# A change to a kernel

A Trainium2 kernel in Tile. Each change is traced through the code before it is run; then its result is given, and at the end why.

## The inputs

From the reference program:

~~~python
kernel_name = 'mk_sandwich_d2_jaxref_r8_966fe1'
~~~

The reference program's inputs, by name, type and shape:

~~~text
L0_attn_hidden_states: float32 [2, 512, 512]
L0_attn_W_in: float32 [2048, 512]
L0_attn_conv_w: float32 [1024, 4]
L0_attn_conv_b: float32 [1024]
L0_attn_W_x: float32 [64, 1024]
L0_attn_W_dt: float32 [1024, 32]
L0_attn_b_dt: float32 [1024]
L0_attn_A_log: float32 [1024, 16]
L0_attn_D: float32 [1024]
L0_attn_W_out: float32 [512, 1024]
L0_ffn_gate_qweight: int32 [64, 1376]
L0_ffn_gate_scales: float16 [4, 1376]
L0_ffn_gate_zeros: int32 [4, 172]
L0_ffn_up_qweight: int32 [64, 1376]
L0_ffn_up_scales: float16 [4, 1376]
L0_ffn_up_zeros: int32 [4, 172]
L0_ffn_down_qweight: int32 [172, 512]
L0_ffn_down_scales: float16 [11, 512]
L0_ffn_down_zeros: int32 [11, 64]
L1_attn_Wq: float32 [512, 16, 32]
L1_attn_bq: float32 [16, 32]
L1_attn_Wk: float32 [512, 16, 1]
L1_attn_bk: float32 [16, 1]
L1_attn_Wv: float32 [512, 16, 1]
L1_attn_bv: float32 [16, 1]
L1_ffn_gate_w: float32 [512, 8]
L1_ffn_up_w: float32 [512, 1024]
L1_ffn_down_w: float32 [1024, 512]
L1_ffn_fc1_w: float32 [512, 256]
L1_ffn_fc2_w: float32 [256, 512]
L1_ffn_expert_w: float32 [256, 256]
L1_ffn_ln_gamma: float32 [512]
L1_ffn_ln_beta: float32 [512]
~~~

## The kernel

This version passes the check below.

~~~python
from contextlib import ExitStack
import concourse.bass as bass
import concourse.tile as tile
from concourse import mybir
from concourse.bass import ts
from concourse.masks import make_identity
from concourse._compat import with_exitstack
F32 = mybir.dt.float32
F32R = mybir.dt.float32r
F16 = mybir.dt.float16
I32 = mybir.dt.int32
AF = mybir.ActivationFunctionType
ALU = mybir.AluOpType
AX = mybir.AxisListType
PSUM = bass.MemoryType.PSUM
DRAM = bass.MemoryType.DRAM
P = 128
B = 2
S = 512
H = 512
KH = H // P
TU = 256
TT = TU // P
NU = B * S // TU
UB = S // TU
TB = S // P
HIST = 4
NW = HIST + TU
D_IN = 1024
NCH = D_IN // P
N_ST = 16
R_DT = 32
N_SSM = R_DT + 2 * N_ST
KCONV = 4
NQ = NCH // 2
NG = 4
TG = P // NG
NGR = N_ST // NG
NRUN = TU // TG
K_DT = 3 * R_DT + 2
INTER = 1376
PACK = 8
IC = [min(P, INTER - i * P) for i in range((INTER + P - 1) // P)]
NP = (len(IC) + 1) // 2
SPLIT = 6
HD = 16
NH = 32
INT, LAT, NE = 1024, 256, 8
N2 = 30
WS = 1024
def side_by_side(*runs):
    live = [[g, n, 0] for g, n in runs]
    while live:
        r = min(live, key=lambda r: r[2] / r[1])
        try:
            next(r[0])
            r[2] += 1
        except StopIteration:
            live.remove(r)
@with_exitstack
def tile_sandwich(
    ctx, tc, x_in, W_inT, chan, W_xT, W_dtT, b_dt, W_outT,
    gate_q, gate_s, gate_z, up_q, up_s, up_z, down_q, down_s, down_z,
    Wq, bq, Wk, bk, Wv, bv,
    gate_w, up_w, down_w, fc1_w, fc2_w, expert_wT, ln_gamma, ln_beta, out,
):
    nc = tc.nc
    def pool(scope, name, bufs=1, space=None):
        kw = {"space": space} if space is not None else {"reuse_waits": "tile"}
        return scope.enter_context(tc.tile_pool(name=name, bufs=bufs, **kw))
    def f32(ap):
        return ap.bitcast(F32)
    const = pool(ctx, "const")
    xpool = pool(ctx, "xres")
    stat = pool(ctx, "stat", 2)
    tmp = pool(ctx, "tmp", 7)
    seq = pool(ctx, "seq")
    dram = pool(ctx, "dram", 1, DRAM)
    ps_da = pool(ctx, "psda", 1, PSUM)
    ps_ht = pool(ctx, "psht", 2, PSUM)
    ps_y = pool(ctx, "psy", 1, PSUM)
    ps_mm = pool(ctx, "psmm", 3, PSUM)
    def t2k(name, dt=F32):
        return tmp.tile([P, 512], dt, tag="t2k", name=name)
    def mm(name):
        return ps_mm.tile([P, 512], F32, tag="mm", name=name)
    def mm3(ps, ops):
        n = len(ops)
        for i, (lh, ll, rh, rl) in enumerate(ops):
            nc.tensor.matmul(ps, lh, rh, start=(i == 0), stop=False)
            nc.tensor.matmul(ps, lh, rl, start=False, stop=False)
            nc.tensor.matmul(ps, ll, rh, start=False, stop=(i == n - 1))
    ident = const.tile([P, P], F32, name="ident")
    make_identity(nc, ident)
    mhalf = const.tile([P, 8], F32, name="mhalf")
    nc.gpsimd.memset(mhalf, -0.5)
    phalf = const.tile([P, TB], F32, name="phalf")
    nc.gpsimd.memset(phalf, 0.5)
    place = const.tile([P, TG], F32, name="place")
    nc.vector.tensor_reduce(place, ident.rearrange("p (t n) -> p t n", n=NG), AX.X, ALU.add)
    x = []
    for t in range(B * S // P):
        xt = xpool.tile([P, H], F32, tag=f"x{t}", name=f"x{t}")
        nc.sync.dma_start(out=xt, in_=x_in[ts(t, P), :])
        x.append(xt)
    NCP = KCONV + 2 + N_ST
    ch = const.tile([P, NCH, NCP], F32, name="ch")
    nc.gpsimd.dma_start(out=ch, in_=chan)
    wx = const.tile([P, NCH, N_SSM], F32, name="wx")
    nc.gpsimd.dma_start(out=wx, in_=W_xT.rearrange("(c p) r -> p c r", p=P))
    def moments(srcs, name):
        mv = stat.tile([P, len(srcs), 2], F32, tag=f"mv{len(srcs)}", name=f"mv_{name}", bufs=6)
        for i, s in enumerate(srcs):
            st = stat.tile([P, 6], F32, tag="st", name=f"st_{name}_{i}", bufs=6)
            nc.vector.bn_stats(st, s)
            nc.vector.bn_aggr(mv[:, i, :], st)
        return mv
    def scale_shift(mv, name):
        n = mv.shape[1]
        rs = stat.tile([P, n], F32, tag=f"rs{n}", name=f"rs_{name}", bufs=6)
        nc.vector.tensor_scalar(rs, mv[:, :, 1], 1e-5, None, ALU.add)
        nc.gpsimd.tensor_tensor(rs, rs, mhalf[:, :n], ALU.pow)
        nm = stat.tile([P, n], F32, tag=f"nm{n}", name=f"nm_{name}", bufs=6)
        nc.vector.scalar_tensor_tensor(nm, mv[:, :, 0], -1.0, rs, ALU.mult, ALU.mult)
        return rs, nm
    def normed_T(xs, xh, xl, c0, name):
        for g in range(0, len(xs), 2):
            rs, nm = scale_shift(moments(xs[g : g + 2], f"{name}_{g}"), f"{name}_{g}")
            for j in range(2):
                i = g + j
                xn = t2k(f"xn_{name}_{i}")
                nc.scalar.activation(
                    xn, xs[i], AF.Identity, bias=nm[:, j : j + 1], scale=rs[:, j : j + 1]
                )
                tp = mm(f"tp_{name}_{i}")
                for kc in range(KH):
                    nc.tensor.transpose(tp[:, ts(kc, P)], xn[:, ts(kc, P)], ident)
                tv = tp.rearrange("p (k t) -> p k t", k=KH)
                cols = slice(c0 + i * P, c0 + (i + 1) * P)
                nc.scalar.copy(xh[:, :, cols], tv)
                nc.vector.tensor_sub(xl[:, :, cols], tv, f32(xh[:, :, cols]))
    def add_normed(xt, src, rs, nm, i, name):
        ln = t2k(f"ln_{name}_{i}")
        nc.scalar.activation(ln, src, AF.Identity, bias=nm[:, i : i + 1], scale=rs[:, i : i + 1])
        nc.gpsimd.tensor_add(xt, xt, ln)
    A = const.tile([P, NCH, N_ST], F32, name="A")
    nc.scalar.activation(A, ch[:, :, KCONV + 2 :], AF.Exp)
    nc.vector.tensor_scalar(A, A, -1.0, None, ALU.mult)
    diagD = const.tile([P, NCH, P], F32, name="diagD")
    hD = const.tile([P, NCH], F32, name="hD")
    nc.vector.tensor_scalar(hD, ch[:, :, KCONV + 1], 0.5, None, ALU.mult)
    for c in range(NCH):
        nc.scalar.activation(diagD[:, c, :], ident, AF.Copy, scale=hD[:, c : c + 1])
    wdt = const.tile([K_DT, D_IN], F32R, name="wdt")
    part = const.tile([P, 2], F32, name="part")
    nc.gpsimd.memset(part[:, 0:1], 1.0)
    nc.gpsimd.memset(part[64:, 0:1], 0.0)
    nc.gpsimd.memset(part[96:97, 0:1], 1.0)
    nc.vector.tensor_scalar(part[:, 1:2], part[:, 0:1], -1.0, 1.0, ALU.mult, ALU.add)
    def prep_dt():
        for i in range(2):
            cs = ts(i, 512)
            wf = t2k(f"wdtf{i}")
            for r in range(3):
                nc.sync.dma_start(out=wf[r * R_DT : (r + 1) * R_DT, :], in_=W_dtT[:, cs])
            for r in range(2):
                nc.sync.dma_start(out=wf[96 + r : 97 + r, :], in_=b_dt[cs].unsqueeze(0))
            w_ = wf[:K_DT, :]
            hi = t2k(f"wdth{i}", F32R)[:K_DT, :]
            nc.vector.tensor_copy(hi, w_)
            nc.vector.tensor_sub(w_, w_, f32(hi))
            nc.vector.tensor_scalar(w_, w_, part[:K_DT, 1:2], None, ALU.mult)
            nc.vector.scalar_tensor_tensor(
                wdt[:, cs], f32(hi), part[:K_DT, 0:1], w_, ALU.mult, ALU.add
            )
    das = []
    for i in range(2):
        da = ps_da.tile([P, 2, TU], F32, tag=f"da{i}", name=f"da{i}")
        nc.vector.memset(da[:, :, 0:1], 0.0)
        das.append(da)
    da_i = [0]
    u_dram, g_dram, z_dram = {}, {}, {}
    hist, xT, u0 = {}, {}, []
    def p0x(k, w, wip):
        first = k * TU % S == 0
        xh = wip.tile([P, KH, NW], F32R, tag="pxh", name=f"pxh{k}")
        xl = wip.tile([P, KH, NW], F32R, tag="pxl", name=f"pxl{k}")
        xT[k] = (xh, xl)
        normed_T(x[k * TT : (k + 1) * TT], xh, xl, HIST, f"m{k}")
        if first:
            for t_ in (xh, xl):
                nc.gpsimd.memset(f32(t_[:, :, 0:HIST]), 0.0)
        else:
            for t_, h_ in zip((xh, xl), hist[k - 1]):
                nc.gpsimd.tensor_copy(t_[:, :, 0:HIST], f32(h_))
        if (k + 1) * TU % S:
            hist[k] = []
            for t_, nm in ((xh, "h"), (xl, "l")):
                h_ = wip.tile([P, KH, HIST], F32R, tag=f"hist{nm}", name=f"hist{nm}{k}")
                nc.gpsimd.tensor_copy(h_, f32(t_[:, :, TU : TU + HIST]))
                hist[k].append(h_)
        yield
        u_dram[k] = []
        for j in range(NQ):
            cv = t2k(f"cv{k}_{j}")
            for i in range(2):
                c = 2 * j + i
                ps = mm(f"px{k}_{c}")
                wh, wl = w["x"][j]
                mm3(
                    ps[:, :NW],
                    [
                        (wh[:, q, ts(i, P)], wl[:, q, ts(i, P)], xh[:, q, :], xl[:, q, :])
                        for q in range(KH)
                    ],
                )
                o = cv[:, ts(i, TU)]
                nc.scalar.activation(
                    o, ps[:, 1 : 1 + TU], AF.Identity,
                    bias=ch[:, c, KCONV : KCONV + 1], scale=ch[:, c, 0:1],
                )
                for q in range(1, KCONV):
                    nc.vector.scalar_tensor_tensor(
                        o, ps[:, 1 + q : 1 + q + TU], ch[:, c, q : q + 1], o, ALU.mult, ALU.add
                    )
                yield
            th = t2k(f"cth{k}_{j}")
            nc.scalar.activation(th, cv, AF.Tanh, scale=0.5)
            u = seq.tile([P, 512], F32, tag="u", name=f"u{k}_{j}", bufs=4)
            nc.vector.scalar_tensor_tensor(u, th, 1.0, cv, ALU.add, ALU.mult)
            ud = dram.tile([P, 512], F32, tag=f"ud{k}_{j}", name=f"ud{k}_{j}")
            nc.sync.dma_start(out=ud, in_=u)
            u_dram[k].append(ud)
            if k == 0:
                u0.append(u)
            yield
    def p0g(k, w):
        xh, xl = xT[k]
        g_dram[k] = []
        for h in range(2):
            gd = dram.tile([P, TT, 512], F32, tag=f"gd{k}_{h}", name=f"gd{k}_{h}")
            for i in range(TT):
                ps = mm(f"pg{k}_{i}_{h}")
                wh, wl = w["g"][h]
                cols = slice(HIST + i * P, HIST + (i + 1) * P)
                mm3(
                    ps,
                    [(xh[:, q, cols], xl[:, q, cols], wh[:, q, :], wl[:, q, :]) for q in range(KH)],
                )
                th = t2k(f"gth{k}_{i}_{h}")
                nc.scalar.activation(th, ps, AF.Tanh, scale=0.5)
                nc.vector.scalar_tensor_tensor(th, th, 1.0, ps, ALU.add, ALU.mult)
                nc.sync.dma_start(out=gd[:, i, :], in_=th)
                yield
            g_dram[k].append(gd)
    cx = {}
    def load_u(k, q, name):
        u = seq.tile([P, 512], F32, tag="u", name=f"{name}{k}_{q}", bufs=4)
        nc.sync.dma_start(out=u, in_=u_dram[k][q])
        return u
    def p0b(k):
        us = u0 if k == 0 else [load_u(k, q, "ub") for q in range(NQ)]
        uv = [u.rearrange("p (c t) -> p c t", c=2) for u in us]
        ps = mm(f"psm{k}")
        for i in range(TT):
            for c in range(NCH):
                nc.tensor.matmul(
                    ps[:, ts(i, N_SSM)], uv[c // 2][:, c % 2, ts(i, P)], wx[:, c, :],
                    start=(c == 0), stop=(c == NCH - 1),
                )
        sm = stat.tile([P, TT, N_SSM], F32, tag="sm", name=f"sm{k}")
        nc.scalar.activation(
            sm, ps[:, : TT * N_SSM].rearrange("p (i r) -> p i r", i=TT), AF.Copy, scale=0.5
        )
        sq = stat.tile([P, TT, N_SSM], F32, tag="sq", name=f"sq{k}", bufs=1)
        nc.gpsimd.tensor_mul(sq, sm, sm)
        ss = stat.tile([P, 3, TT], F32, tag="ss", name=f"ss{k}")
        parts = [(0, R_DT), (R_DT, R_DT + N_ST), (R_DT + N_ST, N_SSM)]
        for j, (lo, hi) in enumerate(parts):
            nc.vector.tensor_reduce(ss[:, j, :], sq[:, :, lo:hi], AX.X, ALU.add)
            nc.vector.tensor_scalar(ss[:, j, :], ss[:, j, :], 1.0 / (hi - lo), 1e-6, ALU.mult, ALU.add)
        sf = ss.rearrange("p j i -> p (j i)")
        nc.gpsimd.tensor_tensor(sf, sf, mhalf[:, : 3 * TT], ALU.pow)
        for j, (lo, hi) in enumerate(parts):
            nc.gpsimd.tensor_mul(
                sm[:, :, lo:hi], sm[:, :, lo:hi],
                ss[:, j, :].unsqueeze(2).to_broadcast([P, TT, hi - lo]),
            )
        yield
        bd = dram.tile([2 * NGR, TU, NG], F32, tag=f"bd{k}", name=f"bd{k}")
        for i in range(TT):
            nc.sync.dma_start(
                out=bd[:, ts(i, P), :].rearrange("g t n -> t g n"),
                in_=sm[:, i, R_DT:].rearrange("p (g n) -> p g n", n=NG),
            )
        cr = stat.tile([NGR * NRUN, P], F32, tag="cr", name=f"cr{k}", bufs=1)
        nc.sync.dma_start(
            out=cr, in_=bd[NGR:].rearrange("g (j t) n -> (g j) (t n)", t=TG)
        )
        tc_ = mm(f"cT{k}")
        nc.tensor.transpose(tc_[:, : NGR * NRUN], cr, ident[: NGR * NRUN, : NGR * NRUN])
        cp = stat.tile([P, NGR, NRUN], F32, tag="cp", name=f"cp{k}")
        nc.scalar.copy(cp, tc_[:, : NGR * NRUN].rearrange("p (g j) -> p g j", g=NGR))
        ts3 = stat.tile([P, TT, K_DT], F32R, tag="ts3", name=f"ts3_{k}", bufs=1)
        nc.gpsimd.memset(f32(ts3[:, :, 96:K_DT]), 1.0)
        nc.vector.tensor_copy(ts3[:, :, 0:R_DT], sm[:, :, 0:R_DT])
        nc.vector.tensor_sub(ts3[:, :, R_DT : 2 * R_DT], sm[:, :, 0:R_DT], f32(ts3[:, :, 0:R_DT]))
        nc.vector.tensor_copy(ts3[:, :, 2 * R_DT : 3 * R_DT], f32(ts3[:, :, 0:R_DT]))
        tt_ = mm(f"tsT{k}")
        for i in range(TT):
            nc.tensor.transpose(tt_[:K_DT, ts(i, P)], f32(ts3[:, i, :]), ident)
        tsT = stat.tile([K_DT, TU], F32R, tag="tsT", name=f"tsT{k}")
        nc.scalar.copy(tsT, tt_[:K_DT, :TU])
        cx[k] = {"dt": [], "du": [], "cp": cp, "bd": bd, "tsT": tsT}
        yield
    def p0dt(k, q):
        u = u0[q] if k == 0 else load_u(k, q, "ud")
        ps = mm(f"pv{k}_{q}")
        for i in range(2):
            nc.tensor.matmul(
                ps[:, ts(i, TU)], wdt[:, ts(2 * q + i, P)], cx[k]["tsT"], start=True, stop=True
            )
        e = t2k(f"e{k}_{q}")
        nc.scalar.activation(e, ps, AF.Abs)
        nc.scalar.activation(e, e, AF.Exp, scale=-1.0)
        lg = t2k(f"lg{k}_{q}")
        nc.scalar.activation(lg, e, AF.Ln, bias=1.0)
        dt = seq.tile([P, 2, TU], F32, tag="dt", name=f"dt{k}_{q}", bufs=4)
        df = dt.rearrange("p c t -> p (c t)")
        nc.vector.scalar_tensor_tensor(df, ps, 0.0, lg, ALU.max, ALU.add)
        nc.vector.tensor_scalar(lg, e, 1.0, 1.0, ALU.add, ALU.subtract)
        nc.gpsimd.tensor_sub(e, e, lg)
        nc.gpsimd.tensor_add(df, df, e)
        du = seq.tile([P, 2, TU], F32, tag="du", name=f"du{k}_{q}", bufs=4)
        nc.vector.scalar_tensor_tensor(
            du.rearrange("p c t -> p (c t)"), u, 0.5, df, ALU.mult, ALU.mult
        )
        cx[k]["dt"].append(dt)
        cx[k]["du"].append(du)
    carry = {}
    def scan(k):
        s = cx[k]
        first = k * TU % S == 0
        last = (k + 1) * TU % S == 0
        z_dram[k] = []
        if not last:
            carry[k] = seq.tile([P, NCH, N_ST], F32, tag="carry", name=f"carry{k}")
        if not first:
            ek = seq.tile([P, NCH, N_ST], F32, tag="ek", name=f"ek{k}")
        brs, csts = [], []
        for g in range(NGR):
            br = seq.tile([P, TU, NG], F32, tag="br", name=f"br{k}_{g}", bufs=4)
            nc.sync.dma_start(out=br, in_=s["bd"][g].partition_broadcast(P))
            brs.append(br)
            cst = seq.tile([P, NRUN, TG], F32, tag="cst", name=f"cst{k}_{g}", bufs=5)
            sh = [P, NRUN, TG]
            nc.gpsimd.tensor_mul(
                cst, place.unsqueeze(1).to_broadcast(sh), s["cp"][:, g, :].unsqueeze(2).to_broadcast(sh)
            )
            csts.append(cst)
        for q in range(NQ):
            dt, du = s["dt"][q], s["du"][q]
            cs = slice(2 * q, 2 * q + 2)
            u = load_u(k, q, "uy")
            y = ps_y.tile([P, TT, 2 * P], F32, tag="y", name=f"y{k}_{q}")
            for i in range(TT):
                for c in range(2):
                    nc.tensor.matmul(
                        y[:, i, ts(c, P)], u[:, c * TU + i * P : c * TU + (i + 1) * P],
                        diagD[:, 2 * q + c, :], start=(i == 0 and c == 0), stop=False,
                        skip_group_check=True,
                    )
            if not first:
                eq = ek[:, cs, :]
                nc.gpsimd.tensor_mul(eq, A[:, cs, :], dt[:, :, 0:1].to_broadcast([P, 2, N_ST]))
                nc.scalar.activation(eq, eq, AF.Exp)
                nc.gpsimd.tensor_mul(eq, eq, carry[k - 1][:, cs, :])
            for g in range(NGR):
                ns = slice(g * NG, (g + 1) * NG)
                bx = seq.tile([P, 2, TU, NG], F32, tag="bx", name=f"bx{k}_{q}_{g}", bufs=2)
                for c in range(2):
                    nc.gpsimd.tensor_mul(
                        bx[:, c], du[:, c, :].unsqueeze(2).to_broadcast([P, TU, NG]), brs[g]
                    )
                if not first:
                    nc.gpsimd.tensor_add(bx[:, :, 0, :], bx[:, :, 0, :], ek[:, cs, ns])
                for n in range(NG):
                    da = das[da_i[0] % 2]
                    da_i[0] += 1
                    for c in range(2):
                        nc.scalar.activation(
                            da[:, c, 1:], dt[:, c, 1:], AF.Exp,
                            scale=A[:, 2 * q + c, g * NG + n : g * NG + n + 1],
                        )
                    flat = bx[:, :, :, n].rearrange("p c t -> p (c t)")
                    nc.vector.tensor_tensor_scan(
                        flat, da.rearrange("p c t -> p (c t)"), flat, 0.0, ALU.mult, ALU.add
                    )
                yield
                if not last:
                    nc.gpsimd.tensor_copy(carry[k][:, cs, ns], bx[:, :, TU - 1, :])
                for i in range(TT):
                    hxs = []
                    for j in range(2):
                        ht = ps_ht.tile([P, 2, 2 * P], F32, tag="ht", name=f"ht{k}_{q}_{g}_{i}_{j}")
                        for r in range(2):
                            t0 = i * P + (2 * j + r) * TG
                            for c in range(2):
                                nc.tensor.transpose(
                                    ht[:, r, ts(c, P)],
                                    bx[:, c, t0 : t0 + TG, :].rearrange("p t n -> p (t n)"), ident,
                                )
                        hx = seq.tile([P, 2, 2 * P], F32, tag="hx", name=f"hx{k}_{q}_{g}_{i}_{j}", bufs=2)
                        nc.scalar.copy(hx, ht)
                        hxs.append(hx)
                    for j in range(2):
                        for r in range(2):
                            b = 2 * j + r
                            nc.tensor.matmul(
                                y[b * TG : (b + 1) * TG, i, :], csts[g][:, i * (P // TG) + b, :],
                                hxs[j][:, r, :], start=False,
                                stop=(g == NGR - 1 and i == TT - 1),
                                skip_group_check=True,
                            )
                yield
            gt = t2k(f"g{k}_{q}")
            gv = gt.rearrange("p (i d) -> p i d", i=TT)
            nc.sync.dma_start(out=gv, in_=g_dram[k][q // 2][:, :, ts(q % 2, 2 * P)])
            nc.vector.tensor_mul(gv, gv, y)
            zd = dram.tile([P, 512], F32, tag=f"zd{k}_{q}", name=f"zd{k}_{q}")
            nc.sync.dma_start(out=zd, in_=gt)
            z_dram[k].append(zd)
            if k + 1 < NU:
                p0dt(k + 1, q)
            yield
    chunks = {}
    def split_to_dram(key, i, src, st, eng):
        if i == 0:
            chunks[key] = [
                dram.tile([P, WS], F32, tag=f"{nm}_{key}", name=f"{nm}_{key}") for nm in "hl"
            ]
        hi = st.tile([P, 512], F32R, tag="phi", name=f"phi_{key}_{i}", bufs=2)
        nc.scalar.copy(hi, src)
        eng.tensor_sub(src, src, f32(hi))
        for d, t_ in zip(chunks[key], (f32(hi), src)):
            nc.sync.dma_start(out=d[:, ts(i, 512)], in_=t_)
    def prep(st):
        def plain(key, part):
            for i in range(2):
                w = st.tile([P, 512], F32, tag="pw", name=f"pw_{key}_{i}")
                src, k = part(i)
                nc.sync.dma_start(out=w.rearrange("p (k n) -> p k n", k=k), in_=src)
                split_to_dram(key, i, w, st, nc.gpsimd)
                yield
        def rows(key, W, k0):
            return plain(key, lambda i: (
                W[(k0 + i) * P : (k0 + i + 1) * P, :].rearrange("(k p) n -> p k n", p=P), 1,
            ))
        def cols(key, W, c0):
            return plain(key, lambda i: (
                W[i * 2 * P : (i + 1) * 2 * P, c0 : c0 + 256].rearrange("(k p) n -> p k n", p=P), 2,
            ))
        for j in range(4):
            yield from rows(f"wo{j}", W_outT, 2 * j)
        shift = st.tile([P, 1], I32, tag="shift", name="shift", bufs=1)
        nc.gpsimd.iota(shift, pattern=[[0, 1]], base=0, channel_multiplier=4)
        nc.vector.tensor_scalar(shift, shift, 28, None, ALU.bitwise_and)
        zd = {}
        for nm, zr in (("g", gate_z), ("u", up_z), ("d", down_z)):
            ng, nz = zr.shape
            r = ng * nz // 8
            zi = st.tile([r, 8], I32, tag="zi", name=f"zi_{nm}")
            nc.sync.dma_start(
                out=zi, in_=zr.rearrange("g n -> (g n)").rearrange("(r w) -> r w", w=8)
            )
            zu = st.tile([r, 8, PACK], I32, tag="zu", name=f"zu_{nm}")
            for j in range(PACK):
                nc.vector.tensor_scalar(
                    zu[:, :, j], zi, 4 * j, 15, ALU.logical_shift_right, ALU.bitwise_and
                )
            zf = st.tile([r, 8, PACK], F16, tag="zf", name=f"zf_{nm}")
            nc.vector.tensor_scalar(zf, zu, 1.0, None, ALU.add)
            z = dram.tile([ng, nz * PACK], F16, tag=f"z_{nm}", name=f"z_{nm}")
            nc.sync.dma_start(
                out=z.rearrange("g n -> (g n)").rearrange("(r w) -> r w", r=r),
                in_=zf.rearrange("r w e -> r (w e)"),
            )
            zd[nm] = z
            yield
        def gptq(key, qw, sc, z, g0, ng, c0, w):
            cs = slice(c0, c0 + w)
            n = WS // ng
            hg = ng // 2
            total = qw.shape[0] * PACK
            for i in range(2):
                q = st.tile([P, hg, n], I32, tag="pw", name=f"q_{key}_{i}")
                s = st.tile([P, hg, n], F16, tag="s", name=f"s_{key}_{i}", bufs=2)
                zz = st.tile([P, hg, n], F16, tag="z", name=f"z_{key}_{i}", bufs=2)
                wf = f32(q)
                gs = [g0 + i * hg + g for g in range(hg)]
                rows = [max(0, min(P, total - g * P)) for g in gs]
                if w < n or min(rows) < P:
                    nc.gpsimd.memset(q, 0)
                    nc.gpsimd.memset(s, 0.0)
                    nc.gpsimd.memset(zz, 0.0)
                for g, r in zip(range(hg), rows):
                    if r:
                        r0 = gs[g] * P // PACK
                        nc.sync.dma_start(
                            out=q[:r, g, :w],
                            in_=qw[r0 : r0 + r // PACK, cs].unsqueeze(1).to_broadcast([r // PACK, PACK, w]),
                        )
                if rows[0]:
                    g1 = gs[0] + sum(r > 0 for r in rows)
                    nc.sync.dma_start(out=s[:, :, :w], in_=sc[gs[0] : g1, cs].partition_broadcast(P))
                    nc.sync.dma_start(out=zz[:, :, :w], in_=z[gs[0] : g1, cs].partition_broadcast(P))
                nc.vector.tensor_scalar(
                    q, q, shift, 15, ALU.logical_shift_right, ALU.bitwise_and
                )
                nc.vector.tensor_tensor(wf, q, zz, ALU.subtract)
                nc.vector.tensor_mul(wf, wf, s)
                split_to_dram(key, i, wf.rearrange("p g n -> p (g n)"), st, nc.vector)
                yield
        for j in range(NP):
            w = sum(IC[2 * j : 2 * j + 2])
            yield from gptq(f"fg{j}", gate_q, gate_s, zd["g"], 0, KH, 256 * j, w)
            yield from gptq(f"fu{j}", up_q, up_s, zd["u"], 0, KH, 256 * j, w)
        for j in range(NP):
            yield from gptq(f"fd{j}", down_q, down_s, zd["d"], 2 * j, 2, 0, H)
        for j in range(4):
            yield from cols(f"lu{j}", up_w, 256 * j)
        yield from cols("f1", fc1_w, 0)
        wex = t2k("wex").rearrange("p (k m) -> p k m", k=LAT // P)
        nc.sync.dma_start(out=wex, in_=expert_wT.rearrange("(k p) m -> p k m", p=P))
        wf2 = []
        for q in range(LAT // P):
            t_ = t2k(f"wf2_{q}")
            nc.sync.dma_start(out=t_, in_=fc2_w[ts(q, P), :])
            wf2.append(t_)
        for i in range(LAT // P):
            ps = mm(f"pw2_{i}")
            for q in range(LAT // P):
                nc.tensor.matmul(
                    ps, wex[:, q, ts(i, P)], wf2[q], start=(q == 0), stop=(q == LAT // P - 1)
                )
            w2 = st.tile([P, 512], F32, tag="pw", name=f"w2_{i}")
            nc.vector.tensor_copy(w2, ps)
            split_to_dram("f2", i, w2, st, nc.gpsimd)
            yield
        for j in range(4):
            yield from rows(f"ld{j}", down_w, 2 * j)
    w48 = [const.tile([P, KH, 3 * HD], F32R, name=f"w48{i}") for i in "hl"]
    wgt = [const.tile([P, KH, NE], F32R, name=f"wgt{i}") for i in "hl"]
    b48 = const.tile([P, 3 * HD], F32, name="b48")
    def prep_small(st):
        wf = t2k("w48f")[:, : KH * 3 * HD].rearrange("p (k d) -> p k d", k=KH)
        nc.sync.dma_start(out=wf[:, :, HD : 2 * HD], in_=Wk.rearrange("(k p) d -> p k d", p=P))
        nc.sync.dma_start(out=wf[:, :, 2 * HD :], in_=Wv.rearrange("(k p) d -> p k d", p=P))
        bqt = t2k("bqt").rearrange("p (d h) -> p d h", d=HD)
        nc.sync.dma_start(out=bqt, in_=bq.partition_broadcast(P))
        nc.sync.dma_start(out=b48[:, HD : 2 * HD], in_=bk.partition_broadcast(P))
        nc.sync.dma_start(out=b48[:, 2 * HD :], in_=bv.partition_broadcast(P))
        for q in range(KH):
            wq = t2k(f"wq{q}").rearrange("p (d h) -> p d h", d=HD)
            nc.sync.dma_start(out=wq, in_=Wq[ts(q, P)])
            nc.vector.tensor_reduce(wf[:, q, 0:HD], wq, AX.X, ALU.add)
        nc.vector.tensor_reduce(b48[:, 0:HD], bqt, AX.X, ALU.add)
        yield
        gf = st.tile([P, KH, NE], F32, tag="gf", name="gf", bufs=1)
        nc.sync.dma_start(out=gf, in_=gate_w.rearrange("(k p) e -> p k e", p=P))
        for (hi, lo), f in ((w48, wf), (wgt, gf)):
            nc.vector.tensor_copy(hi, f)
            nc.vector.tensor_sub(lo, f, f32(hi))
        yield
    class Mem:
        def __init__(self, st, n, wide=True, spare=False):
            self.st, self.n, self.wide, self.spare, self.i = st, n, wide, spare, 0
        def weights(self, shape, name):
            self.i += 1
            if self.spare and self.i % 2:
                t_ = seq.tile([P, 2] + shape[1:], F32R, tag="bx", name=f"ws_{name}", bufs=2)
                return t_[:, 0], t_[:, 1]
            pl, tag, bufs = (seq, "br", 4) if self.spare else (self.st, "ws", 8)
            return [pl.tile(shape, F32R, tag=tag, name=f"ws{i}_{name}", bufs=bufs) for i in "hl"]
        def pair(self, name):
            if self.spare:
                return [
                    seq.tile([P, 512], F32R, tag=tag, name=f"{name}{i}", bufs=4)
                    for i, tag in (("h", "u"), ("l", "dt"))
                ]
            return [self.st.tile([P, 512], F32R, tag="pr", name=f"{name}{i}", bufs=14) for i in "hl"]
        def wide_pair(self, name):
            if self.wide:
                return [
                    self.st.tile([P, KH, self.n], F32R, tag=f"x{i}", name=f"x{i}_{name}") for i in "hl"
                ]
            tag = "xl" if self.spare else "xh"
            t_ = self.st.tile([P, 2, KH, self.n], F32R, tag=tag, name=f"x_{name}")
            return t_[:, 0], t_[:, 1]
        def row(self, name):
            pl, tag, bufs = (seq, "hx", 2) if self.spare else (self.st, "half", 4)
            return pl.tile([P, H], F32, tag=tag, name=name, bufs=bufs)
        def row16(self, name):
            pl, tag, bufs = (seq, "cst", 5) if self.spare else (self.st, "pr", 14)
            return pl.tile([P, H], F16, tag=tag, name=name, bufs=bufs)
    def post(us, mem, gam, bet):
        t0 = us[0] * TT
        xs = x[t0 : (us[-1] + 1) * TT]
        nt = len(xs)
        n = nt * P
        per = 512 // n
        b = us[0]
        def load(key, shape):
            r = mem.weights(shape, f"{key}_{b}")
            for d, t_ in zip(chunks[key], r):
                nc.sync.dma_start(
                    out=f32(t_), in_=d.rearrange("p (a b) -> p a b", a=shape[1])
                )
            return r
        def normed(name):
            xh, xl = mem.wide_pair(f"{name}{b}")
            normed_T(xs, xh, xl, 0, f"{name}{b}")
            return xh, xl
        def first(w, i, cnt, m, name):
            wh, wl = w
            ps = mm(name)
            for s_ in range(cnt):
                cs = slice((i + s_) * P, (i + s_) * P + m)
                mm3(
                    ps[:m, ts(s_, n)],
                    [(wh[:, q, cs], wl[:, q, cs], xh[:, q, :], xl[:, q, :]) for q in range(KH)],
                )
            return ps[:m, : cnt * n]
        def inner(hi, lo, cnt, m, e):
            return [(hi[:, ts(s_, n)], lo[:, ts(s_, n)], m, e + s_) for s_ in range(cnt)]
        def second(srcs, ws, i, name):
            ps = mm(name)
            mm3(
                ps,
                [
                    (
                        h[:m, ts(i, P)], l[:m, ts(i, P)],
                        ws[c // 2][0][:m, c % 2, :], ws[c // 2][1][:m, c % 2, :],
                    )
                    for h, l, m, c in srcs
                ],
            )
            return ps
        for k in us:
            srcs = []
            for q in range(NQ):
                z = t2k(f"z{k}_{q}")
                nc.sync.dma_start(out=z, in_=z_dram[k][q])
                tp = mm(f"pz{k}_{q}")
                for c in range(2):
                    for i in range(TT):
                        nc.tensor.transpose(
                            tp[:, c * TU + i * P : c * TU + (i + 1) * P],
                            z[:, i * TU + c * P : i * TU + (c + 1) * P], ident,
                        )
                hi, lo = mem.pair(f"zT{k}_{q}")
                nc.scalar.activation(hi, tp, AF.Copy, scale=0.5)
                nc.vector.scalar_tensor_tensor(lo, tp, 0.5, f32(hi), ALU.mult, ALU.subtract)
                for c in range(2):
                    srcs.append((hi[:, ts(c, TU)], lo[:, ts(c, TU)], P, 2 * q + c))
                yield
            wo = [load(f"wo{j}", [P, 2, H]) for j in range(4)]
            pss = []
            for i in range(TT):
                pss.append(second(srcs, wo, i, f"po{k}_{i}"))
                yield
            rs, nm = scale_shift(moments(pss, f"mo{k}"), f"mo{k}")
            for i in range(TT):
                add_normed(x[k * TT + i], pss[i], rs, nm, i, f"mo{k}")
            yield
        xh, xl = normed("f")
        yield
        its, parts = [], []
        o16s = []
        for j in range(NP):
            wg, wu = load(f"fg{j}", [P, KH, 2 * P]), load(f"fu{j}", [P, KH, 2 * P])
            ms = IC[2 * j : 2 * j + 2]
            for i in range(0, len(ms), per):
                e, m = 2 * j + i, ms[i]
                cnt = min(per, len(ms) - i)
                pg = first(wg, i, cnt, m, f"pfg{b}_{e}")
                yield
                pu = first(wu, i, cnt, m, f"pfu{b}_{e}")
                yield
                th = t2k(f"fth{b}_{e}")[:m, : cnt * n]
                nc.scalar.activation(th, pg, AF.Tanh, scale=0.5)
                nc.vector.scalar_tensor_tensor(th, th, 1.0, pg, ALU.add, ALU.mult)
                nc.vector.scalar_tensor_tensor(th, th, 0.5, pu, ALU.mult, ALU.mult)
                hi, lo = mem.pair(f"it{b}_{e}")
                nc.scalar.copy(hi[:m, : cnt * n], th)
                nc.gpsimd.tensor_sub(lo[:m, : cnt * n], th, f32(hi[:m, : cnt * n]))
                its += inner(hi, lo, cnt, m, e)
                yield
            if 2 * j + 2 == SPLIT or j == NP - 1:
                ws = {c: load(f"fd{c}", [P, 2, H]) for c in sorted({e // 2 for *_, e in its})}
                for i in range(nt):
                    ps = second(its, ws, i, f"fo{b}_{i}_{j}")
                    if j < NP - 1:
                        t_ = mem.row(f"fp{b}_{i}")
                        nc.scalar.copy(t_, ps)
                        parts.append(t_)
                    else:
                        o16 = mem.row16(f"o16_{b}_{i}")
                        nc.vector.tensor_add(o16, parts[i], ps)
                        o16s.append(o16)
                    yield
                its = []
        mv = moments(o16s, f"fo{b}")
        mv16 = stat.tile([P, nt, 2], F16, tag=f"mv16_{nt}", name=f"mv16_{b}")
        nc.vector.tensor_copy(mv16, mv)
        ve = stat.tile([P, nt], F16, tag=f"ve{nt}", name=f"ve{b}")
        nc.vector.tensor_scalar(ve, mv16[:, :, 1], 1.0013580322265625e-05, None, ALU.add)
        sd16 = stat.tile([P, nt], F16, tag=f"sd16_{nt}", name=f"sd16_{b}")
        nc.gpsimd.tensor_tensor(sd16, ve, phalf[:, :nt], ALU.pow)
        rs = stat.tile([P, nt], F32, tag=f"rs16_{nt}", name=f"rs16_{b}")
        nc.vector.reciprocal(rs, sd16)
        for i, o16 in enumerate(o16s):
            nc.vector.tensor_scalar(o16, o16, mv16[:, i, 0:1], None, ALU.subtract)
            nc.vector.tensor_scalar(o16, o16, rs[:, i : i + 1], None, ALU.mult)
            nc.gpsimd.tensor_add(xs[i], xs[i], o16)
        yield
        xh, xl = normed("a")
        yield
        for g in range(0, nt, 2):
            ps = mm(f"pqkv{b}_{g}")
            for i in range(2):
                cols = ts(g + i, P)
                mm3(
                    ps[:, i * 64 : i * 64 + 3 * HD],
                    [(xh[:, q, cols], xl[:, q, cols], w48[0][:, q, :], w48[1][:, q, :]) for q in range(KH)],
                )
            qkv = stat.tile([P, 2, 3 * HD], F32, tag="qkv", name=f"qkv{b}_{g}")
            nc.vector.tensor_add(
                qkv, ps[:, :128].rearrange("p (i d) -> p i d", i=2)[:, :, : 3 * HD],
                b48.unsqueeze(1).to_broadcast([P, 2, 3 * HD]),
            )
            yield
            qv, kv, vv = (qkv[:, :, j * HD : (j + 1) * HD] for j in range(3))
            full = [P, 2, HD, HD]
            ends = stat.tile([P, 2, 2], F32, tag="ends", name=f"ends{b}_{g}")
            nc.vector.tensor_reduce(ends[:, 0, :], kv, AX.X, ALU.max)
            nc.vector.tensor_reduce(ends[:, 1, :], kv, AX.X, ALU.min)
            m2 = stat.tile([P, 2, 2, HD], F32, tag="m2", name=f"m2{b}_{g}")
            for j in range(2):
                nc.vector.tensor_mul(
                    m2[:, j], qv, ends[:, j, :].unsqueeze(2).to_broadcast([P, 2, HD])
                )
            mx = stat.tile([P, 2, HD], F32, tag="mx", name=f"mx{b}_{g}")
            nc.vector.tensor_max(mx, m2[:, 0], m2[:, 1])
            sc = t2k(f"sc{b}_{g}").rearrange("p (i d e) -> p i d e", i=2, d=HD)
            nc.gpsimd.tensor_mul(
                sc, qv.unsqueeze(3).to_broadcast(full), kv.unsqueeze(2).to_broadcast(full)
            )
            nc.vector.tensor_sub(sc, sc, mx.unsqueeze(3).to_broadcast(full))
            nc.scalar.activation(sc, sc, AF.Exp, scale=HD**-0.5)
            den = stat.tile([P, 2, HD], F32, tag="den", name=f"den{b}_{g}")
            nc.vector.tensor_reduce(den, sc, AX.X, ALU.add)
            nc.vector.reciprocal(den, den)
            nc.gpsimd.tensor_mul(sc, sc, vv.unsqueeze(2).to_broadcast(full))
            o = stat.tile([P, 2, HD], F32, tag="ao", name=f"ao{b}_{g}")
            nc.vector.tensor_reduce(o, sc, AX.X, ALU.add)
            nc.vector.tensor_mul(o, o, den)
            rs, nm = scale_shift(moments([o[:, i, :] for i in range(2)], f"ao{b}_{g}"), f"ao{b}_{g}")
            for i in range(2):
                nc.scalar.activation(
                    o[:, i, :], o[:, i, :], AF.Identity, bias=nm[:, i : i + 1], scale=rs[:, i : i + 1]
                )
                xv = xs[g + i].rearrange("p (d h) -> p d h", h=NH)
                nc.gpsimd.tensor_add(xv, xv, o[:, i, :].unsqueeze(2).to_broadcast([P, HD, NH]))
            yield
        xh, xl = normed("l")
        yield
        ps = mm(f"plg{b}")
        for i in range(nt):
            cols = ts(i, P)
            mm3(
                ps[:, i * NE : (i + 1) * NE],
                [(xh[:, q, cols], xl[:, q, cols], wgt[0][:, q, :], wgt[1][:, q, :]) for q in range(KH)],
            )
        lg = stat.tile([P, nt, NE], F32, tag=f"lg{nt}", name=f"lg{b}")
        nc.scalar.copy(lg, ps[:, : nt * NE].rearrange("p (i e) -> p i e", i=nt))
        rw = stat.tile([P, nt], F32, tag=f"rw{nt}", name=f"rw{b}")
        for i in range(nt):
            top = stat.tile([P, 8], F32, tag="top", name=f"top{b}_{i}")
            nc.vector.max(top, lg[:, i, :])
            nc.vector.tensor_add(rw[:, i : i + 1], top[:, 0:1], top[:, 1:2])
        yield
        w = load("f1", [P, KH, 2 * P])
        lat = []
        for i in range(0, 2, per):
            ps = first(w, i, per, P, f"pf1_{b}_{i}")
            hi, lo = mem.pair(f"lat{b}_{i}")
            nc.scalar.copy(hi, ps)
            nc.vector.tensor_sub(lo, ps, f32(hi))
            lat += inner(hi, lo, per, P, i)
            yield
        wf2 = [load("f2", [P, 2, H])]
        os = []
        for i in range(nt):
            ps = second(lat, wf2, i, f"pr{b}_{i}")
            o = mem.row(f"lo{b}_{i}")
            nc.scalar.activation(o, ps, AF.Copy, scale=rw[:, i : i + 1])
            os.append(o)
            yield
        hid = []
        for j in range(4):
            w = load(f"lu{j}", [P, KH, 2 * P])
            for i in range(0, 2, per):
                e = 2 * j + i
                ps = first(w, i, per, P, f"plu{b}_{e}")
                r = t2k(f"hr{b}_{e}")
                nc.scalar.activation(r, ps, AF.Relu)
                nc.vector.scalar_tensor_tensor(r, ps, 0.0, r, ALU.max, ALU.mult)
                hi, lo = mem.pair(f"hid{b}_{e}")
                nc.scalar.copy(hi, r)
                nc.gpsimd.tensor_sub(lo, r, f32(hi))
                hid += inner(hi, lo, per, P, e)
                yield
            if j % 2:
                ws = {c: load(f"ld{c}", [P, 2, H]) for c in (j - 1, j)}
                for i, o in enumerate(os):
                    ps = second(hid, ws, i, f"pd{b}_{i}_{j}")
                    nc.vector.tensor_add(o, o, ps)
                    yield
                hid = []
        for g in range(0, nt, 2):
            og = os[g : g + 2]
            rs, nm = scale_shift(moments(og, f"lo{b}_{g}"), f"lo{b}_{g}")
            for i, o in enumerate(og):
                nc.scalar.activation(o, o, AF.Identity, bias=nm[:, i : i + 1], scale=rs[:, i : i + 1])
                nc.gpsimd.tensor_mul(o, o, gam)
                nc.gpsimd.tensor_add(o, o, bet)
            yield
            rs, nm = scale_shift(moments(og, f"lx{b}_{g}"), f"lx{b}_{g}")
            for i, o in enumerate(og):
                t = t0 + g + i
                add_normed(x[t], o, rs, nm, i, f"lx{b}_{g}")
                nc.sync.dma_start(out=out[ts(t, P), :], in_=x[t])
            yield
    def chain(*gens):
        for g in gens:
            yield from g
    def some(g, n):
        for _ in range(n):
            try:
                next(g)
            except StopIteration:
                return
            yield
    def run(*gens):
        side_by_side((chain(*gens), 1))
    with ExitStack() as early:
        wip = pool(early, "wip")
        st = pool(early, "prep", 3)
        w = {"x": [], "g": []}
        def load_win(e0, parts, name):
            for hi, lo, j in parts:
                for q in range(2):
                    ft = st.tile([P, 2, 256], F32, tag="pw", name=f"{name}{j}_{q}")
                    c0 = e0 + 256 * j
                    nc.sync.dma_start(
                        out=ft,
                        in_=W_inT[2 * q * P : 2 * (q + 1) * P, c0 : c0 + 256].rearrange(
                            "(k p) n -> p k n", p=P
                        ),
                    )
                    ks = slice(2 * q, 2 * q + 2)
                    nc.scalar.copy(hi[:, ks, :], ft)
                    nc.vector.tensor_sub(lo[:, ks, :], ft, f32(hi[:, ks, :]))
        for j in range(NQ):
            w["x"].append([wip.tile([P, KH, 256], F32R, name=f"wix{i}{j}") for i in "hl"])
        for h in range(2):
            w["g"].append([wip.tile([P, KH, 512], F32R, name=f"wig{i}{h}") for i in "hl"])
        load_win(0, [(hi, lo, j) for j, (hi, lo) in enumerate(w["x"])], "wix")
        prep_dt()
        run(p0x(0, w, wip), p0b(0))
        for q in range(NQ):
            p0dt(0, q)
        load_win(
            D_IN,
            [
                (hi[:, :, ts(j, 256)], lo[:, :, ts(j, 256)], 2 * h + j)
                for h, (hi, lo) in enumerate(w["g"]) for j in range(2)
            ],
            "wig",
        )
        pr = chain(prep_small(st), prep(st))
        run(p0g(0, w))
        side_by_side(
            (chain(p0x(1, w, wip), p0b(1)), 11),
            (some(pr, 10), 10),
        )
        side_by_side(
            (scan(0), 36),
            (chain(p0g(1, w), p0x(2, w, wip), p0b(2), p0g(2, w)), 25),
            (some(pr, 40), 40),
        )
        side_by_side(
            (scan(1), 36),
            (chain(p0x(3, w, wip), p0b(3), p0g(3, w)), 20),
            (pr, 40),
        )
    late = ctx.enter_context(ExitStack())
    st = pool(late, "late")
    gam = st.tile([P, H], F32, name="gam")
    nc.sync.dma_start(out=gam, in_=ln_gamma.partition_broadcast(P))
    bet = st.tile([P, H], F32, name="bet")
    nc.sync.dma_start(out=bet, in_=ln_beta.partition_broadcast(P))
    p2 = post([2], Mem(st, TU, wide=False), gam, bet)
    side_by_side(
        (chain(scan(2), scan(3)), 72),
        (chain(post([0, 1], Mem(st, S), gam, bet), some(p2, N2)), 95 + N2),
    )
    side_by_side((post([3], Mem(st, TU, wide=False, spare=True), gam, bet), 60), (p2, 60 - N2))
def kernel(**inputs):
    import numpy as np
    import concourse.bacc as bacc
    from concourse.bass_utils import run_bass_kernel_spmd
    a = {k: np.asarray(v) for k, v in inputs.items()}
    m, f, t, l = "L0_attn_", "L0_ffn_", "L1_attn_", "L1_ffn_"
    def per_channel(v):
        return v.reshape(NCH, P, -1).transpose(1, 0, 2)
    chan = np.concatenate(
        [per_channel(a[m + k]) for k in ("conv_w", "conv_b", "D", "A_log")], axis=2
    )
    given = {
        "x_in": a[m + "hidden_states"].reshape(B * S, H),
        "W_inT": a[m + "W_in"].T,
        "chan": chan,
        "W_xT": a[m + "W_x"].T,
        "W_dtT": a[m + "W_dt"].T,
        "b_dt": a[m + "b_dt"],
        "W_outT": a[m + "W_out"].T,
        "gate_q": a[f + "gate_qweight"], "gate_s": a[f + "gate_scales"], "gate_z": a[f + "gate_zeros"],
        "up_q": a[f + "up_qweight"], "up_s": a[f + "up_scales"], "up_z": a[f + "up_zeros"],
        "down_q": a[f + "down_qweight"], "down_s": a[f + "down_scales"], "down_z": a[f + "down_zeros"],
        "Wq": a[t + "Wq"], "bq": a[t + "bq"],
        "Wk": a[t + "Wk"][:, :, 0], "bk": a[t + "bk"][:, 0],
        "Wv": a[t + "Wv"][:, :, 0], "bv": a[t + "bv"][:, 0],
        "gate_w": a[l + "gate_w"], "up_w": a[l + "up_w"], "down_w": a[l + "down_w"],
        "fc1_w": a[l + "fc1_w"], "fc2_w": a[l + "fc2_w"], "expert_wT": a[l + "expert_w"].T,
        "ln_gamma": a[l + "ln_gamma"], "ln_beta": a[l + "ln_beta"],
    }
    nc = bacc.Bacc("TRN2", target_bir_lowering=False, num_devices=1)
    arrays, args = {}, []
    for name, v in given.items():
        v = np.ascontiguousarray(v)
        arrays[f"in_{name}"] = v
        args.append(
            nc.dram_tensor(f"in_{name}", v.shape, mybir.dt.from_np(v.dtype), kind="ExternalInput").ap()
        )
    args.append(nc.dram_tensor("out_0", (B * S, H), F32, kind="ExternalOutput").ap())
    with tile.TileContext(nc, schedule_with_timeline_sim=True) as tc:
        tile_sandwich(tc, *args)
    r = run_bass_kernel_spmd(nc, [arrays], core_ids=[0])
    return r.results[0]["out_0"].reshape(B, S, H)
~~~

## The check

Each version is built for the chip and then run in the instruction-level simulator with its race detector on. The run must end, and the outputs must be finite and agree with the reference within bounds. A version can fail by a data race, a semaphore race, a deadlock, NaN or inf, wrong values, a read of memory that it has not written, or a refusal by the build. The simulator fills memory that was never written with NaN and refuses most reads of bytes that still belong to an earlier tile. Tile gives a tile its slot at its first write; tiles of one tag take their slots in the order in which the code first writes them, while other ready work may be reordered; a deadlock over slots is found when the kernel is built. The race detector takes semaphore waits and drains, with what follows from them, as order. Queue order serves between TensorE's matmuls and transposes, except in the row-tile case below; on another engine it does not order a compute instruction's write after an earlier compute instruction's read, whatever the distance. It also counts as data races, when nothing orders them, two engines on one PSUM bank and 32-partition quadrant, reads included; two matmuls from different row tiles of one tiling mode into one bank and quadrant; and two Pool instructions in which different Q7 cores both read or both write the same 16 partitions, the cores being counted from each operand's start partition. A wait on an engine's compute instruction covers its earlier compute instructions. Most reads of SBUF or PSUM bytes last written under another tensor's name are refused, padding included.

## Change 1, to the kernel above

~~~diff
--- before.py
+++ after.py
@@ -46,7 +46,7 @@
 HD = 16
 NH = 32
 INT, LAT, NE = 1024, 256, 8
-N2 = 30
+N2 = 60
 WS = 1024
 def side_by_side(*runs):
     live = [[g, n, 0] for g, n in runs]
@@ -916,7 +916,7 @@
         (chain(scan(2), scan(3)), 72),
         (chain(post([0, 1], Mem(st, S), gam, bet), some(p2, N2)), 95 + N2),
     )
-    side_by_side((post([3], Mem(st, TU, wide=False, spare=True), gam, bet), 60), (p2, 60 - N2))
+    side_by_side((post([3], Mem(st, TU, wide=False, spare=True), gam, bet), 60), (p2, max(1, max(1, max(1, max(1, 60 - N2))))))
 def kernel(**inputs):
     import numpy as np
     import concourse.bacc as bacc
~~~

### Trace

1. Hunks in order. Hunk 1: `N2 = 30` becomes 60; it feeds `some(p2, N2)`, the weight `95 + N2`, and the weight `60 - N2`. Hunk 2: the last weight becomes `max(1, ...(60 - N2))`, which is 1. No tile, tag, shape, bank or operand changes; only the order in which Python emits the work of `scan(2)`, `scan(3)`, `post([0, 1])`, `p2` and `post([3])`.

2. Is there a division by zero in `r[2] / r[1]`? 60 - 60 is 0, but the nested `max` gives 1. The weights are then 72, 155, 60 and 1. This closes.

3. Yields of a scan: NQ = 4, each with NGR = 4 groups of two yields plus one at the end, so 4 * 9 = 36. Two scans give 72.

4. Yields of `post([0, 1])`: nt = 4, n = 512, per = 1. Per k: 4 + 2 + 1 = 7, so 14; normed f 15; eleven inner blocks of three 48; two `second` rounds of four 56; then 57; normed a 58; two attention groups of two 62; normed l 63; logits 64; f1 two 66; os four 70; lu eight 78; ld eight 86; tail four 90. The constant 95 is only a weight.

5. Yields of `post([2])`: nt = 2, n = 256, per = 2. 7, 8, six blocks of three 26, `second` four 30, 31, 32, 34, 35, 36, f1 37, os 39, lu 43, ld 47, tail 49. So `some(p2, 60)` meets StopIteration after 49 and returns; all of p2 is now emitted in the first call.

6. Does p2 read `z_dram[2][q]` before `scan(2)` appends it? The 91st call on the post side starts p2 and happens once 90/155 = 0.581 is the smallest ratio, so the scan side stands at about 42 of 72 (41.8 rounded up). `scan(2)` appends q = 0 by step 9 and q = 3 by step 36. All four entries exist, and the DMAs `out=zd, in_=gt` precede the reads in code, so Tile records the dependence. Before the change the start was near 90/125, step 52. The margin shrinks to about six steps but holds.

7. Last trips: p2 ends at 139/155 = 0.897, scan step about 65; the remaining seven scan steps run alone. Only then does the second `side_by_side` start `post([3])`, so `z_dram[3]` is full. The spent p2 has key 0/1; its `next` raises StopIteration and `live.remove(r)` drops it. A spent generator raises again harmlessly.

8. Can slots deadlock with p2 fully beside `scan(3)`? p2 has `spare=False`: tags `ws` 8, `pr` 14, `half` 4, `xh` 1, all in `late`; the scan uses `seq`. Shared are `t2k` (7) and `mm` (3). `scan(3)` takes no `mm`, since `k + 1 < NU` is false for k = 3; p2 holds at most two (`pss`, or pg and pu) across yields. `scan(3)`'s `gt` lives within one step, as do p2's th, r, z and sc.

9. And `post([0, 1])` beside `scan(2)`, at a new ratio? `p0dt(3, q)` takes one `mm`, released by readers in the same step, and `pss` or pg/pu hold two: three slots suffice. Its `e` and `lg` plus one post temporary fit in seven.

10. Slots inside p2: `pr` holds four pairs of zT, 8 of 14; then three pairs of it plus two o16, 8; hid two pairs. `ws` holds four pairs for wo, 8 of 8; at j = 2 the fg, fu and fd loads follow released ones. `half` holds two of 4. `xh` is one [P, 2, 4, 256] tile of 8192 bytes, as large as the wide [P, 4, 512], and `post([0, 1])` has finished emitting its readers before p2 writes it.

11. `post([3])` now runs without a neighbour. It takes `bx`, `br`, `u`, `dt`, `hx`, `cst` after `scan(3)` has emitted every reader. wo needs bx 2 and br 4, the exact counts. Its `xl` follows the wide `xl` of `post([0, 1])`. With p2 gone, pressure on `mm` falls from four held to two.

12. PSUM: `da`, `ht`, `y` and `mm` are separate tiles, so the new overlap puts no two engines on one bank outside Tile's tracking. Accumulation groups in `y` span yields, but no other tile shares that bank, so a `first_mm` elsewhere cannot clear its bits; the Trainium skill's PSUM page limits the clearing to the bank written.

13. Weighing: nothing found fails. The riskiest access is p2's early read of `z_dram[2]`, closed by the scan standing at 42 when 36 suffice. The forecast is a pass, with small residual risk in the scheduler's slot choices.

Verdict before the run: it passes the check (chance of passing: 94 in 100).

### Result

The version passed the check.

## Why change 1 passed

A near version deadlocked:

~~~text
DeadlockException: Deadlock detected!
Tile wsh_fu0_3_8777 (needed by I-8779, InstDMACopy from kernel.py::616) is waiting for a slot of tag 'br' of pool 'seq' (bufs=4); all of that tag's slots are held by wsh_wo1_3_8610, wsh_wo3_3_8617, wsl_wo1_3_8611, wsl_wo3_3_8618.
Tile ws_fg0_3_8774 (needed by I-8775, InstDMACopy from kernel.py::616) is waiting for a slot of tag 'bx' of pool 'seq' (bufs=2); all of that tag's slots are held by ws_wo0_3_8607, ws_wo2_3_8614.
Tile po3_1_8671 (needed by I-8672, InstMatmult from kernel.py::90) is waiting for a slot of tag 'mm' of pool 'psmm' (bufs=3); all of that tag's slots are held by pfg2_8_8582, pfu2_8_8646, po3_0_8621.
[cut]
~~~

From that version to this one:

~~~diff
--- before.py
+++ after.py
@@ -47,5 +47,5 @@
 NH = 32
 INT, LAT, NE = 1024, 256, 8
-N2 = 20
+N2 = 60
 WS = 1024
 def side_by_side(*runs):
@@ -917,5 +917,5 @@
         (chain(post([0, 1], Mem(st, S), gam, bet), some(p2, N2)), 95 + N2),
     )
-    side_by_side((post([3], Mem(st, TU, wide=False, spare=True), gam, bet), 60), (p2, max(1, 60 - N2)))
+    side_by_side((post([3], Mem(st, TU, wide=False, spare=True), gam, bet), 60), (p2, max(1, max(1, max(1, max(1, 60 - N2))))))
 def kernel(**inputs):
     import numpy as np
~~~

The easiest place to break is tag `mm`, with three slots. `post` keeps `pg` and `pu` across a yield and keeps both tiles of `pss`, so two posts interleaved in those phases need four.

With `N2 = 60`, `some(p2, N2)` drains all 49 yields of `post([2])` beside `scan(3)`, which takes no `mm` because `if k + 1 < NU` is false. `post([3])` then runs alone.

With `N2 = 20`, p2 enters the last `side_by_side` with its e = 8 block ahead. The message names the four: `pfg2_8`, `pfu2_8` and `po3_0` hold the slots, and `po3_1` waits.

The rest of the cycle is likely, since the message is cut. `add_normed` needs statistics of both po3 tiles, so `po3_0` stays held. At the tie 6/60 = 4/40, `min` takes `post([3])` first, so its `ln` tiles precede `fth2_8` in tag `t2k`. The readers of `pfg2_8` then wait behind tiles that need `po3_1`.

The waits on `br` and `bx` follow, since the `wo` weights also feed `po3_1`.

The deciding rule, first writes of one tag in code order, comes from the stated check. The slot counts come from the code.

On a chip. No chip run of this version is shown, and a pass in the simulator leaves that open.

The trace in hindsight. The forecast was right. Steps 5, 7 and 8 decided it: 49 yields exhaust p2 before `post([3])` begins, and `scan(3)` adds no `mm` tile.

One step is false. Step 11 says "pressure on `mm` falls from four held to two". In the kernel before the change, `N2 = 30` stops p2 exactly after its last FFN `second` (26 + 4 = 30), and no later phase of p2 holds an `mm` tile across a yield. At most two were held across yields there, both by `post([3])`. Four is the count of the near version.

The other yield counts, the starts at scan steps 42 and 52, and the 8192 bytes recount correctly. The pass settles the slot doubts of steps 8 to 11 for the build.

To carry over. When a change moves the point where one generator pauses and another starts, list the tiles each holds across its yields at that point, sum them per tag against `bufs`, and check whether their readers queue behind the other generator's tiles in a second shared tag.
